# A change to a kernel

A Trainium2 kernel in raw Bass. Each change is traced through the code before it is run; then its result is given, and at the end why.

## The inputs

The reference program's inputs, by name, type and shape:

~~~text
x: float32 [8, 112, 256]
ctx_768: float32 [8, 375, 192]
g_xattn: float32 [1]
g_ffn: float32 [1]
L0_xattn_Wq: float32 [256, 256]
L0_xattn_bq: float32 [256]
L0_xattn_Wk: float32 [192, 256]
L0_xattn_bk: float32 [256]
L0_xattn_Wv: float32 [192, 256]
L0_xattn_bv: float32 [256]
L0_xattn_Wo: float32 [256, 256]
L0_xattn_bo: float32 [256]
L0_ffn_wg: float32 [256, 8]
L0_ffn_W: float32 [8, 256, 256]
L0_ffn_b: float32 [8, 256]
~~~

## The kernel

This version passes the check below. Parts that the changes do not touch are left out, as marked.

~~~python
from contextlib import ExitStack
import numpy as np
import concourse.bass as bass
from concourse import mybir
F32 = mybir.dt.float32
BF16 = mybir.dt.bfloat16
I32 = mybir.dt.int32
ALU = mybir.AluOpType
ACT = mybir.ActivationFunctionType
AX = mybir.AxisListType
B, NQ, D = 8, 112, 256
NK, DC = 375, 192
H, HD = 16, 16
E, CAP = 8, 112
SLOTS = E * CAP
EPS = 1e-5
SCALE = HD ** -0.5
KC = DC // 2
NCH = 3
CK = NK // NCH
G = H // 4
UNITS = G * NCH
HALF = UNITS // 2
KQ = NK + NQ
APART = 8
K_PART = (0, 0, 0, 1, 1, 2)
Q_PART = (0, 1, 2, 0, 1, 0)
NPROD = len(K_PART)
MAXROW = 128 - 2
LAID = 16 * 2 * NPROD
TWO_ONES = float(np.array([0x3F803F80], np.uint32).view(np.float32)[0])
FAR = 4096
RING = 3
ROW = 2 * D + 2
GATE, TOKEN, X1 = D, D + 1, D + 2
HEADS = ((0, 1), (2,), (3, 4), (5, 6), (7,), (8, 9), (10,), (11, 12), (13,), (14, 15), (), ())
LATE_HEADS = ((0, 1), (2, 3), (4, 5), (6, 7), (8, 9), (10,), (11, 12), (13,), (14, 15), (), (), ())
UNIT = tuple((n,) for n in range(UNITS))
TWO_UNITS = tuple((2 * n, 2 * n + 1) if n < HALF else () for n in range(UNITS))
LAST = B - 1
FIRST_OF_LAST = ((), (), (), (), (), (), (), (0,), (1,), (2, 3), (4,), (5,))
ROUTED = ((0, 6), (6, 7), (7, 8))
SENT = B - 1
def heads_in(t, n):
    return (HEADS if t + 2 < B else LATE_HEADS)[n]
def units_in(t, n):
    return (UNIT if t + 2 < B else TWO_UNITS)[n]
def build(nc, x, ctxT, gx, gf, wq, bq, wk, wv, wo, bo, wg, wT, be, out):
    slots = nc.dram_tensor("slots", (SLOTS, ROW), F32).ap()
    out_rows = out.rearrange("b n d -> (b n) d")
    with ExitStack() as stack:
        def sb(name, shape, dt=F32):
            return stack.enter_context(nc.sbuf_tensor(name, shape, dt))
        def ps(name, shape):
            return stack.enter_context(nc.psum_tensor(name, shape, F32))
        def sem(name):
            return stack.enter_context(nc.semaphore(name))
# ... lines 58 to 73 left out
        before = sb("before", [NQ, NQ], BF16)
# ... lines 75 to 92 left out
        q6 = q6_flat[:, :, :].rearrange("p r (h n) -> p r h n", n=NQ)
        v_sb = sb("v_sb", [128, RING, NCH, H, 32])
        nmax = sb("nmax", [NQ, H])
        mparts = sb("mparts", [NQ, 2, H], BF16)
        mrows = sb("mrows", [2 * H, NQ], BF16)
        last_mrows = sb("last_mrows", [H, 2, NQ], BF16)
        prob = sb("prob", [128, UNITS, 4 * NQ])
# ... lines 100 to 118 left out
        xin = sb("xin", [CAP, E, ROW])
        last_parts = mparts[:, :, :].rearrange("p j h -> p (j h)").rearrange("p (a j h) -> p a j h", a=2, j=2)
        bq_sb, bq_rest = prob[0:3, 0, 0:D], prob[0:3, 1, 0:D]
        bq_part = prob[0:3, 2, 0:D].bitcast(BF16).rearrange("p (j n) -> p j n", j=2)
# ... lines 123 to 125 left out
        xinT = [xnT[:, e, :, :] for e in range(E - 1)] + [xnT[:, B, :, :]]
        sc = [ps(f"sc{i}", [128, 512]) for i in range(2)]
        st = [ps(f"sT{i}", [128, 512]) for i in range(2)]
        pj = ps("pj", [128, 2, 512])
        pv = ps("pv", [128, 512])
        misc = ps("misc", [128, 512])
        s_x = sem("first_x_loaded")
        s_x12 = sem("x_1_2_loaded")
# ... lines 134 to 167 left out
        s_mp = sem("max_parts_ready")
        s_mT = sem("max_parts_in_psum")
        s_mrows = sem("max_rows_ready")
        s_mrow = sem("max_rows_laid")
        s_st = sem("scoresT_in_psum")
        s_p = sem("probs_ready")
# ... lines 174 to 179 left out
        s_op = sem("wo_product_in_psum")
        s_x1 = sem("x1_ready")
        s_stat2 = sem("variance_2_ready")
        s_rstd2 = sem("rstd_2_ready")
        s_xn2 = sem("xn2_ready")
# ... lines 185 to 197 left out
        s_place = sem("places_in_psum")
        s_slot = sem("slots_ready")
        s_empty = sem("empty_rows_ready")
        s_token = sem("token_numbers_ready")
# ... lines 202 to 220 left out
        def k_done(b):
            return 1 if b == 0 else 2 + b
        def q_done(b):
            return 2 + b
        def k_psum(b):
            return pj[:, :, 0:NK]
        def q_psum(b):
            if b == 0:
                return st[1][:, 0:2 * NQ].rearrange("p (m n) -> p m n", m=2)
            return pj[:, :, NK:KQ]
        def v_psum01(b):
            return (sc[0][0:CK, :] if b == 0 else pj[0:CK, 0, :]).rearrange(
                "p (c h d) -> p c h d", c=2, h=H)
        def v_psum2(b):
            return (sc[1][0:CK, 0:D] if b == 0 else pj[0:CK, 1, 0:D]).rearrange("p (h d) -> p h d", h=H)
        XN_TURNS = (((0, 1), st[0]), ((1, 3), misc), ((3, 5), st[0]), ((5, 7), st[1]), ((7, 8), misc))
        def logits_at(lo, hi):
            return misc[0:NQ, 448 + lo * E:448 + hi * E]
        def places_at(lo, hi):
            return misc[0:NQ, 256:256 + (hi - lo) * E]
        dense_banks = (st[0], st[1], pv, sc[0])
        block = stack.enter_context(nc.Block())
        @block.sync
        def _(sp):
            ctx_b = ctxT.rearrange("c p b n -> p b c n")
            def load_ctx(b):
                sp.dma_start(ctx_sb[0:KC, b % RING, :, :], ctx_b[:, b, :, :])\
                  .then_inc(s_ctx[b % RING], 16)
            def lay_keys(b, part):
                for j in range(NPROD):
                    if K_PART[j] == part:
                        sp.dma_start(k6[j:128:APART, b % RING, :, :], parts_k[:, b % 2, part, :, :])\
                          .then_inc(s_laid[b % RING], 16)
            def lay_queries(b, part):
                for j in range(NPROD):
                    if Q_PART[j] == part:
                        sp.dma_start(q6[j:128:APART, b % RING, :, :], parts_q[:, b % 2, part, :, :])\
                          .then_inc(s_laid[b % RING], 16)
# ... lines 259 to 264 left out
            def load_expert(e):
                sp.dma_start(wT_sb[:, e, :, :], wT[e].rearrange("c p f -> p c f")).then_inc(s_wT, 16)
# ... lines 267 to 285 left out
            for t in range(B + 1):
# ... lines 287 to 292 left out
                if t < LAST:
                    sp.wait_ge(s_mrows, t + 1)
                    sp.dma_start(q6[MAXROW:128, t % RING, :, :], mrows[:, :]).then_inc(s_mrow, 16)
                if 1 <= t and t + 2 < B:
                    sp.wait_ge(s_st, UNITS * t)
                    lay(t + 2)
# ... lines 299 to 308 left out
                if t == 6:
                    sp.wait_ge(s_x1, 6)
                    sp.dma_start(out_v[:, 0:6, :], rows[:, 0:6, X1:X1 + D]).then_inc(s_outx, 16)
            for part in range(2):
                sp.wait_ge(s_mrows, LAST + part + 1)
                sp.dma_start(q6[MAXROW:128, LAST % RING, part * 8:part * 8 + 8, :], last_mrows[:, part, :])\
                  .then_inc(s_mrow, 16)
            sp.wait_ge(s_x1, 7)
            sp.dma_start(out_v[:, 6, :], rows[:, 6, X1:X1 + D]).then_inc(s_outx, 16)
            sp.wait_ge(s_scat, 16 * SENT)
# ... lines 319 to 327 left out
        def _(pe):
            def turn_xn(n):
                (lo, hi), bank = XN_TURNS[n]
                pe.wait_ge(s_xn, hi)
                for b in range(lo, hi):
                    for c in range(2):
                        at = (2 * (b - lo) + c) * NQ
                        mm = pe.transpose(bank[:, at:at + NQ], xn[:, b, c * 128:(c + 1) * 128],
                                          ident[0:NQ, 0:NQ])
                mm.then_inc(s_xnT, 1)
            def project_k(b, m):
                if m == 0:
                    pe.wait_ge(s_ctx[b % RING], 16 * (b // RING + 1))
                    if b >= 1:
                        pe.wait_ge(s_rest, 2 * b)
                        pe.wait_ge(s_ve, 2 * (b - 1))
                for c in range(2):
                    mm = pe.matmul(pj[:, m, 0:NK], wk_sb[:, c, m * 128:(m + 1) * 128],
                                   ctx_sb[:, b % RING, c, :], start=(c == 0), stop=(c == 1))
                if b == 0 and m == 1:
                    mm.then_inc(s_kq, 1)
            def project_q(b, m):
                cols = slice(m * 128, (m + 1) * 128)
                at = q_psum(b)[:, m, :]
                for c in range(2):
                    pe.matmul(at, wq_sb[:, c, cols], xnT[:, b, c, :], start=(c == 0), stop=False)
                if b == 0:
                    mm = pe.matmul(at, bq_sb[0:1, cols], ones_row, start=False, stop=True)
                else:
                    mm = pe.matmul(at, bq_rows[:, cols], ones_b[:, :], start=False, stop=True)
                if m == 1:
                    mm.then_inc(s_kq, 1)
            def project_v(b, n):
                at = v_psum01(b)[:, n, :, :] if n < 2 else v_psum2(b)
                for c in range(2):
                    mm = pe.matmul(at.rearrange("p h d -> p (h d)"),
                                   ctx_sb[:, b % RING, c, n * CK:(n + 1) * CK], wv_sb[:, c, :],
                                   start=(c == 0), stop=(c == 1))
                if n >= 1:
                    mm.then_inc(s_v, 1)
            def scores(b, h):
                if h == 0:
                    pe.wait_ge(s_laid[b % RING], LAID * (b // RING + 1))
                if 16 * b + h >= 2:
                    pe.wait_ge(s_max, 16 * b + h - 1)
                if h == 0 and b > 0:
                    pe.wait_ge(s_mrows, b)
                pe.matmul(sc[h % 2][0:NQ, 0:NK], q6[0:MAXROW, b % RING, h, :], k6[0:MAXROW, b % RING, h, :],
                          start=True, stop=True).then_inc(s_sc, 1)
            def turn_max(b):
                pe.wait_ge(s_mp, b + 1)
                pe.matmul(sc[0][0:2 * H, 0:NQ], mparts[:, :, :].rearrange("p j h -> p (j h)"),
                          ident_b[:, :], start=True, stop=True).then_inc(s_mT, 1)
            def turn_last_max(part):
                pe.wait_ge(s_mp, LAST + part + 1)
                if part == 0:
                    pe.wait_ge(s_ve, 2 * B)
                pe.matmul(pj[0:H, part, 0:NQ], last_parts[:, part, :, :].rearrange("p j h -> p (j h)"),
                          ident_b[:, :], start=True, stop=True).then_inc(s_mT, 1)
            def scores_T(b, n):
                g, c = divmod(n, NCH)
                if n == 0:
                    pe.wait_ge(s_mrow, 16 * (b + 1))
                if b == LAST and n == HALF:
                    pe.wait_ge(s_mrow, 16 * (b + 2))
                if UNITS * b + n >= 2:
                    pe.wait_ge(s_p, UNITS * b + n - 1)
                for j in range(4):
                    h = 4 * g + j
                    mm = pe.matmul(st[n % 2][0:CK, j * NQ:(j + 1) * NQ],
                                   k6[:, b % RING, h, c * CK:(c + 1) * CK], q6[:, b % RING, h, :],
                                   start=True, stop=True)
                mm.then_inc(s_st, 1)
            def probs_v(b, n):
                g, c = divmod(n, NCH)
                pe.wait_ge(s_p, UNITS * b + n + 1)
                if n == 0:
                    pe.wait_ge(s_ve, 2 * b + 2)
                    if b == 0:
                        pe.wait_ge(s_vones, 1)
                    else:
                        pe.wait_ge(s_pvT, b)
                for j in range(4):
                    mm = pe.matmul(pv[32 * j:32 * j + 32, g * NQ:(g + 1) * NQ],
                                   v_sb[0:CK, b % RING, c, 4 * g + j, :],
                                   prob[0:CK, n, j * NQ:(j + 1) * NQ],
                                   start=(c == 0), stop=(c == NCH - 1), tile_position=(0, 32 * j))
                if n % HALF == HALF - 1:
                    mm.then_inc(s_pv, 1)
            def half_of_probs_v(b, part):
                for n in range(part * HALF, (part + 1) * HALF):
                    probs_v(b, n)
            def through_wo(b):
                pe.wait_ge(s_on, b + 1)
                for g in range(2):
                    mm = pe.matmul(misc[0:NQ, 0:D], onorm[:, g, :], wo_sb[:, g, :],
                                   start=(g == 0), stop=(g == 1))
                mm.then_inc(s_op, 1)
            def turn_xn2(b):
                pe.wait_ge(s_xn2, b + 1)
                for c in range(2):
                    mm = pe.transpose(misc[:, c * NQ:(c + 1) * NQ],
                                      rows[:, b, c * 128:(c + 1) * 128], ident[0:NQ, 0:NQ])
                mm.then_inc(s_x2T, 1)
            def logits(b):
                pe.wait_ge(s_x2Te, b + 1)
                for c in range(2):
                    mm = pe.matmul(logits_at(b, b + 1), x2T[:, b, c, :], wg_sb[:, c, :],
                                   start=(c == 0), stop=(c == 1))
                mm.then_inc(s_lg, 1)
            def places(n):
                lo, hi = ROUTED[n]
                pe.wait_ge(s_mask, n + 1)
                at = places_at(lo, hi)
                for b in range(hi - 1):
                    own_from = max(lo, b + 1)
                    pe.matmul(at[:, (own_from - lo) * E:], every[:, :],
                              maskb[:, b:b + 1, :].to_broadcast([NQ, hi - own_from, E]),
                              start=(b == 0), stop=False, skip_group_check=True)
                pe.matmul(at, before[:, :], maskb[:, lo:hi, :], start=False, stop=True,
                          skip_group_check=True).then_inc(s_place, 1)
            pe.wait_ge(s_wk, 16)
            pe.wait_ge(s_dconst, 1)
            project_k(0, 0)
            project_k(0, 1)
            pe.wait_ge(s_ident, 1)
            turn_xn(0)
            pe.wait_ge(s_wq, 32)
            pe.wait_ge(s_xnTe, 1)
            project_q(0, 0)
            project_q(0, 1)
            pe.wait_ge(s_wv, 16)
            for n in range(NCH):
                project_v(0, n)
            pe.wait_ge(s_cones, 2)
            project_k(1, 0)
            project_k(1, 1)
            turn_xn(1)
            pe.wait_ge(s_bq, 1)
            pe.wait_ge(s_xnTe, 2)
            project_q(1, 0)
            project_q(1, 1)
            pe.wait_ge(s_ve, 2)
            for t in range(B):
                if t == 1:
                    pe.wait_ge(s_wo, 16)
                    pe.wait_ge(s_wg, 16)
                for n in range(UNITS):
                    heads = heads_in(t, n)
                    for h in heads[0:1]:
                        scores(t, h)
                    if t + 2 < B:
                        if n in (0, 1):
                            project_k(t + 2, n)
                        if n in (2, 3):
                            if t == 0 and n == 2:
                                turn_xn(2)
                            if t == 0 and n == 3:
                                turn_xn(3)
                            if t == 1 and n == 2:
                                turn_xn(4)
                                pe.wait_ge(s_xnTe, len(XN_TURNS) - 1)
                            if t == 5 and n == 2:
                                pe.wait_ge(s_xnTe, len(XN_TURNS))
                            project_q(t + 2, n - 2)
                    if 2 <= t < LAST and n == 4:
                        through_wo(t - 2)
                    if t + 1 < B and n in (7, 8, 9):
                        if n == 7:
                            pe.wait_ge(s_rest, min(2 * t + 6, 2 * B))
                            pe.wait_ge(s_ve, 2 * t + 2)
                        project_v(t + 1, n - 7)
                    for h in heads[1:]:
                        scores(t, h)
                    if n == 0 and 2 <= t < LAST:
                        half_of_probs_v(t - 2, 1)
                    if 1 <= t < 6 and n == HALF:
                        half_of_probs_v(t - 1, 0)
                    if t >= 1:
                        for u in units_in(t, n):
                            scores_T(t - 1, u)
                    if t == LAST:
                        for u in FIRST_OF_LAST[n]:
                            scores_T(LAST, u)
                    if 2 <= t < LAST:
                        if n == 9:
                            turn_xn2(t - 2)
                        if n == 10:
                            logits(t - 2)
                    if t >= 6:
                        if n == 4:
                            half_of_probs_v(t - 1, 0)
                        if n == 7:
                            half_of_probs_v(t - 1, 1)
                        if n == 11:
                            through_wo(t - 1)
                    if t == LAST:
                        if n == 1:
                            turn_xn2(LAST - 2)
                        if n == 3:
                            logits(LAST - 2)
                        if n == 4:
                            turn_last_max(0)
                        if n == 5:
                            pe.wait_ge(s_tri, 2)
                            places(0)
                        if n == 9:
                            turn_last_max(1)
                    elif n == 10:
                        turn_max(t)
            turn_xn2(LAST - 1)
            for u in range(HALF, UNITS):
                scores_T(LAST, u)
                if u == HALF:
                    half_of_probs_v(LAST, 0)
                if u == HALF + 1:
                    logits(LAST - 1)
                if u == HALF + 4:
                    places(1)
            half_of_probs_v(LAST, 1)
            def turn_expert(e):
                pe.wait_ge(s_xin[e], 16)
                if e >= 2:
                    pe.wait_ge(s_xinTe, e - 1)
                for c in range(2):
                    mm = pe.transpose(sc[e % 2][:, c * CAP:(c + 1) * CAP],
                                      xin[:, e, c * 128:(c + 1) * 128], ident[0:CAP, 0:CAP])
                mm.then_inc(s_xinT, 1)
# ... lines 556 to 563 left out
            def dense(n):
                for c in range(2):
                    mm = pe.matmul(dense_banks[n][0:NQ, :], x2T[:, B - 1, c, :],
                                   wT_sb[:, 2 * n:2 * n + 2, c, :], start=(c == 0), stop=(c == 1))
                mm.then_inc(s_dense, 1)
            pe.wait_ge(s_wT, 16 * E)
            pe.wait_ge(s_slot, 2)
            turn_expert(0)
            turn_expert(1)
# ... lines 573 to 579 left out
            product(3)
            turn_xn2(LAST)
            turn_expert(5)
            product(4)
            logits(LAST)
            turn_expert(6)
            product(5)
# ... lines 587 to 589 left out
            pe.wait_ge(s_mix, 1)
            pe.transpose(misc[0:E, 0:NQ], mix[:, :], ident[0:NQ, 0:NQ]).then_inc(s_mixT, 1)
            product(7)
            dense(0)
            pe.wait_ge(s_mixTe, 1)
            pe.wait_ge(s_be8, 16)
            pe.matmul(misc[0:NQ, 0:D], mixT[:, :], be8, start=True, stop=True).then_inc(s_bias, 1)
            for n in range(1, 4):
                dense(n)
        @block.scalar
        def _(act):
            act.dma_start(x_sb[:, 0, :], x[0, :, :]).then_inc(s_x, 16)
            act.dma_start(wq_sb[:, :, :], wq.rearrange("c p n -> p c n")).then_inc(s_wq, 16)
            act.dma_start(bq_sb, bq[0, :].partition_broadcast(3)).then_inc(s_wq, 16)
            def leave(dst, src, signal):
                nc.scalar.activation(dst, src, ACT.Copy).then_inc(signal, 1)
            def leave_xnT(n):
                (lo, hi), bank = XN_TURNS[n]
                act.wait_ge(s_xnT, n + 1)
                leave(xnT[:, lo:hi, :, :].rearrange("p b c n -> p (b c n)"),
                      bank[:, 0:2 * (hi - lo) * NQ], s_xnTe)
            def leave_hi_k(b):
                act.wait_ge(s_kq, k_done(b))
                if b >= 2:
                    act.wait_ge(s_laid[(b - 2) % RING], LAID * ((b - 2) // RING + 1))
                leave(parts_k[:, b % 2, 0, :, :], k_psum(b), s_hi)
            def leave_hi_q(b):
                act.wait_ge(s_kq, q_done(b))
                leave(parts_q[:, b % 2, 0, :, :], q_psum(b), s_hi)
            def leave_mid_k(b):
                act.wait_ge(s_rest, 2 * b + 1)
                leave(parts_k[:, b % 2, 1, :, :], rest_k[:, :, :], s_mid)
            def leave_mid_q(b):
                act.wait_ge(s_rest, 2 * b + 2)
                leave(parts_q[:, b % 2, 1, :, :], rest_q[:, :, :], s_mid)
            def leave_v01(b):
                act.wait_ge(s_v, 2 * b + 1)
                if b >= RING:
                    act.wait_ge(s_pv, 2 * (b - RING) + 2)
                leave(v_sb[0:CK, b % RING, 0:2, :, 0:HD], v_psum01(b), s_ve)
            def leave_v2(b):
                act.wait_ge(s_v, 2 * b + 2)
                leave(v_sb[0:CK, b % RING, 2, :, 0:HD], v_psum2(b), s_ve)
            def probs(b, n):
                act.wait_ge(s_st, UNITS * b + n + 1)
                if b >= 1:
                    act.wait_ge(s_pv, 2 * (b - 1) + n // HALF + 1)
                nc.scalar.activation(prob[0:CK, n, :], st[n % 2][0:CK, 0:4 * NQ], ACT.Exp,
                                     scale=SCALE).then_inc(s_p, 1)
            def leave_max_rows(b):
                act.wait_ge(s_mT, b + 1)
                if b >= 1:
                    act.wait_ge(s_mrow, 16 * b)
                leave(mrows[:, :], sc[0][0:2 * H, 0:NQ], s_mrows)
            def leave_last_max(part):
                act.wait_ge(s_mT, LAST + part + 1)
                leave(last_mrows[:, part, :], pj[0:H, part, 0:NQ], s_mrows)
            def lay_queries_0(part, ready):
                act.wait_ge(ready, 2)
                for j in range(NPROD):
                    if Q_PART[j] == part:
                        act.dma_start(q6[j:128:APART, 0, :, :], parts_q[:, 0, part, :, :])\
                          .then_inc(s_laid[0], 16)
            def leave_x2T(b):
                act.wait_ge(s_x2T, b + 1)
                leave(x2T[:, b, :, :].rearrange("p c n -> p (c n)"), misc[:, 0:2 * NQ], s_x2Te)
            def router_exp(n):
                lo, hi = ROUTED[n]
                act.wait_ge(s_shift, n + 1)
                nc.scalar.activation(expd[:, lo:hi, :], shifted[:, lo:hi, :], ACT.Exp).then_inc(s_exp, 1)
            leave_xnT(0)
            leave_hi_k(0)
            leave_hi_q(0)
            leave_mid_k(0)
            act.wait_ge(s_pad, 2)
            lay_queries_0(0, s_hi)
            leave_mid_q(0)
            leave_v01(0)
            leave_v2(0)
            lay_queries_0(1, s_mid)
            lay_queries_0(2, s_lo)
            leave_xnT(1)
            leave_hi_k(1)
            leave_hi_q(1)
            leave_mid_k(1)
            leave_mid_q(1)
            act.wait_ge(s_gate, 32)
            nc.scalar.activation(tanh_sb[:, :], gate_sb[:, :], ACT.Tanh).then_inc(s_tanh, 1)
            for t in range(B):
                for n in range(UNITS):
                    if t == 0 and n == 2:
                        leave_xnT(2)
                    if t == 0 and n == 3:
                        leave_xnT(3)
                    if t == 1 and n == 2:
                        leave_xnT(4)
                    if t >= 1:
                        for u in units_in(t, n):
                            probs(t - 1, u)
                    if t == LAST:
                        for u in FIRST_OF_LAST[n]:
                            probs(LAST, u)
                    if t + 2 < B:
                        if n == 4:
                            leave_hi_k(t + 2)
                            leave_hi_q(t + 2)
                        if n == 6:
                            leave_mid_k(t + 2)
                            leave_mid_q(t + 2)
                    if 2 <= t < LAST and n == 9:
                        leave_x2T(t - 2)
                    if t == LAST:
                        if n == 1:
                            leave_x2T(LAST - 2)
                        if n == 4:
                            leave_last_max(0)
                            router_exp(0)
                        if n == 9:
                            leave_last_max(1)
                    if t + 1 < B:
                        if n == 9:
                            leave_v01(t + 1)
                        if n == 10:
                            leave_v2(t + 1)
                            leave_max_rows(t)
            for u in range(HALF, UNITS):
                probs(LAST, u)
                if u == HALF:
                    leave_x2T(LAST - 1)
                if u == HALF + 3:
                    router_exp(1)
            def leave_expert(e):
                act.wait_ge(s_xinT, e + 1)
                leave(xinT[e].rearrange("p c n -> p (c n)"), sc[e % 2][:, 0:2 * CAP], s_xinTe)
            for e in range(4):
                leave_expert(e)
            leave_expert(4)
            leave_x2T(LAST)
            leave_expert(5)
            leave_expert(6)
            router_exp(2)
            leave_expert(7)
            act.wait_ge(s_mixT, 1)
            leave(mixT[:, :], misc[0:E, 0:NQ], s_mixTe)
        @block.vector
        def _(dve):
            chained = [0]
            def link(ins):
                chained[0] += 1
                ins.then_inc(s_chain, 1)
                dve.wait_ge(s_chain, chained[0])
# ... lines 741 to 747 left out
            def normalise(n, lo, hi):
                dve.wait_ge(s_rstd, n + 1)
                for b in range(lo, hi):
                    nc.vector.scalar_tensor_tensor(xn[:, b, :], x_sb[:, b, :], mv1[:, b, 0:1],
                                                   rs1[:, b:b + 1].to_broadcast([NQ, D]),
                                                   ALU.subtract, ALU.mult).then_inc(s_xn, 1)
            def rest_of_k(b):
                dve.wait_ge(s_hi, 1 if b == 0 else 2 * b + 2)
                if b >= 1:
                    dve.wait_ge(s_lo, 2 * b)
                nc.vector.tensor_tensor(rest_k[:, :, :], k_psum(b), parts_k[:, b % 2, 0, :, :],
                                        ALU.subtract).then_inc(s_rest, 1)
            def rest_of_q(b):
                dve.wait_ge(s_hi, 2 * b + 2)
                nc.vector.tensor_tensor(rest_q[:, :, :], q_psum(b), parts_q[:, b % 2, 0, :, :],
                                        ALU.subtract).then_inc(s_rest, 1)
            def take_max(b, h):
                dve.wait_ge(s_sc, 16 * b + h + 1)
                nc.vector.tensor_reduce(nmax[:, h:h + 1], sc[h % 2][0:NQ, 0:NK], axis=AX.X, op=ALU.max,
                                        negate=True).then_inc(s_max, 1)
            def split_max(b):
                dve.wait_ge(s_max, 16 * (b + 1))
                if b >= 1:
                    dve.wait_ge(s_mT, b)
                nc.vector.tensor_copy(mparts[:, 0, :], nmax[:, :]).then_inc(s_mhi, 1)
                dve.wait_ge(s_mhi, b + 1)
                nc.vector.tensor_tensor(mparts[:, 1, :], nmax[:, :], mparts[:, 0, :], ALU.subtract)\
                    .then_inc(s_mp, 1)
            def split_last_max(part):
                these = slice(part * 8, part * 8 + 8)
                dve.wait_ge(s_max, 16 * LAST + 8 * (part + 1))
                if part == 0:
                    dve.wait_ge(s_mT, LAST)
                nc.vector.tensor_copy(last_parts[:, part, 0, :], nmax[:, these]).then_inc(s_mhi, 1)
                dve.wait_ge(s_mhi, LAST + part + 1)
                nc.vector.tensor_tensor(last_parts[:, part, 1, :], nmax[:, these], last_parts[:, part, 0, :],
                                        ALU.subtract).then_inc(s_mp, 1)
            def split_query_bias():
                dve.wait_ge(s_wq, 32)
                link(nc.vector.tensor_copy(bq_part[:, 0, :], bq_sb))
                link(nc.vector.tensor_tensor(bq_rest, bq_sb, bq_part[:, 0, :], ALU.subtract))
                link(nc.vector.tensor_copy(bq_part[:, 1, :], bq_rest))
                dve.wait_ge(s_bqz, 1)
                link(nc.vector.tensor_tensor(bq_rows[0:3, :], bq_rest, bq_part[:, 1, :], ALU.subtract))
                link(nc.vector.tensor_copy(bq_rows[0:2, :], bq_part[0:2, 1, :]))
                nc.vector.tensor_copy(bq_rows[0:1, :], bq_part[0:1, 0, :]).then_inc(s_bq, 1)
            turned = pvT[:, :].rearrange("p (k i) -> p k i", i=32)
            blocks = NQ * G // 32
            def turn_heads(b):
                dve.wait_ge(s_pv, 2 * b + 2)
                nc.vector.transpose(pvT[:, :], pv[:, 0:G * NQ]).then_inc(s_pvT, 1)
            def invert_sums(b):
                dve.wait_ge(s_pvT, b + 1)
                nc.vector.reciprocal(rden[:, :], turned[:, :, HD]).then_inc(s_rden, 1)
            def scale_heads(b):
                dve.wait_ge(s_rden, b + 1)
                nc.vector.tensor_tensor(
                    onT[:, :].rearrange("p (k s d) -> p s k d", s=2, d=HD),
                    pvT[:, :].rearrange("p (s k i) -> p s k i", s=2, i=32)[:, :, :, 0:HD],
                    rden[:, :].rearrange("p (s k) -> p s k", s=2).unsqueeze(3)
                              .to_broadcast([128, 2, blocks // 2, HD]), ALU.mult).then_inc(s_onT, 1)
            def turn_back(b):
                dve.wait_ge(s_onT, b + 1)
                nc.vector.transpose(onorm[:, :, :].rearrange("p g n -> p (g n)"), onT[:, :])\
                    .then_inc(s_on, 1)
            def normalise_heads(b):
                turn_heads(b)
                invert_sums(b)
                scale_heads(b)
                turn_back(b)
            def add_x(b):
                dve.wait_ge(s_op, b + 1)
                nc.vector.scalar_tensor_tensor(rows[:, b, X1:X1 + D], misc[0:NQ, 0:D], tanh_sb[:, 0:1],
                                               x_sb[:, b, :], ALU.mult, ALU.add).then_inc(s_x1, 1)
            def sums_2(b):
                dve.wait_ge(s_x1, b + 1)
                nc.vector.bn_stats(st2[:, b, :], rows[:, b, X1:X1 + D]).then_inc(s_bn2, 1)
            def variance_2(b):
                dve.wait_ge(s_bn2, b + 1)
                nc.vector.bn_aggr(mv2[:, b, :], st2[:, b, :]).then_inc(s_stat2, 1)
            def normalise_2(b):
                dve.wait_ge(s_rstd2, b - 5)
                nc.vector.tensor_scalar(rows[:, b, 0:D], rows[:, b, X1:X1 + D], mv2[:, b, 0:1],
                                        rs2[:, b:b + 1], ALU.subtract, ALU.mult).then_inc(s_xn2, 1)
            def top_expert(n):
                lo, hi = ROUTED[n]
                lg = logits_at(lo, hi).rearrange("p (b e) -> p b e", e=E)
                each = [NQ, hi - lo, E]
                dve.wait_ge(s_lg, hi)
                link(nc.vector.tensor_reduce(lmax[:, lo:hi], lg, axis=AX.X, op=ALU.max))
                top = lmax[:, lo:hi].unsqueeze(2).to_broadcast(each)
                nc.vector.tensor_tensor(shifted[:, lo:hi, :], lg, top, ALU.subtract).then_inc(s_shift, 1)
                link(nc.vector.tensor_tensor(hit[:, lo:hi, :], lg, top, ALU.is_equal))
                link(nc.vector.scalar_tensor_tensor(cand[:, lo:hi, :], hit[:, lo:hi, :], -float(E),
                                                    expert_no[:, lo:hi, :], ALU.mult, ALU.add))
                link(nc.vector.tensor_reduce(idx[:, lo:hi], cand[:, lo:hi, :], axis=AX.X, op=ALU.min))
                nc.vector.tensor_tensor(maskb[:, lo:hi, :], cand[:, lo:hi, :],
                                        idx[:, lo:hi].unsqueeze(2).to_broadcast(each), ALU.is_equal)\
                    .then_inc(s_mask, 1)
            def gates(n):
                lo, hi = ROUTED[n]
                dve.wait_ge(s_exp, n + 1)
                link(nc.vector.tensor_reduce(esum[:, lo:hi], expd[:, lo:hi, :], axis=AX.X, op=ALU.add))
                link(nc.vector.reciprocal(esum[:, lo:hi], esum[:, lo:hi]))
                link(nc.vector.tensor_scalar(rows[:, lo:hi, GATE], esum[:, lo:hi], tanh_sb[:, 1:2], None,
                                             ALU.mult))
# ... lines 854 to 859 left out
            def assign(n):
                lo, hi = ROUTED[n]
                nc.vector.tensor_scalar(first[:, lo:hi], idx[:, lo:hi], float(E), float(CAP),
                                        ALU.add, ALU.mult)
                find_places(n)
                nc.vector.tensor_scalar(lost[:, lo:hi], place[:, lo:hi], float(CAP), float(FAR),
                                        ALU.is_ge, ALU.mult)
                link(nc.vector.tensor_tensor(slotf[:, lo:hi], first[:, lo:hi], place[:, lo:hi], ALU.add))
                nc.vector.tensor_tensor(slot[:, lo:hi], slotf[:, lo:hi], lost[:, lo:hi], ALU.add)\
                    .then_inc(s_slot, 1)
            def weigh_last():
                b = B - 1
# ... lines 872 to 885 left out
            rest_of_q(0)
            dve.wait_ge(s_x12, 16)
            statistics(1, 3)
            dve.wait_ge(s_xrest, 16)
            statistics(3, B)
            normalise(1, 1, 3)
            split_query_bias()
            rest_of_k(1)
            rest_of_q(1)
            for t in range(B):
                for n in range(UNITS):
                    heads = heads_in(t, n)
                    for h in heads[0:1]:
                        take_max(t, h)
                    if t == 0 and n == 0:
                        normalise(2, 3, B)
                    if 2 <= t < LAST:
                        if n == 1:
                            turn_heads(t - 2)
                        if n == 2:
                            invert_sums(t - 2)
                        if n == 3:
                            turn_back(t - 2)
                        if n == 6:
                            if t == 2:
                                dve.wait_ge(s_xbo, 1)
                            add_x(t - 2)
                        if n == 7:
                            sums_2(t - 2)
                    if t + 2 < B and n == 5:
                        rest_of_k(t + 2)
                    for h in heads[1:]:
                        take_max(t, h)
                    if 2 <= t < LAST:
                        if n == 2:
                            scale_heads(t - 2)
                        if n == 7:
                            variance_2(t - 2)
                    if t + 2 < B and n == 5:
                        rest_of_q(t + 2)
                    if t == 0 and n == 7:
                        dve.wait_ge(s_tanh, 1)
                        dve.wait_ge(s_bo, 16)
                        nc.vector.tensor_scalar(tbo[:, :], bo_sb[:, :], tanh_sb[:, 0:1], None, ALU.mult)\
                            .then_inc(s_tbo, 1)
                    if t >= 6:
                        if n == 8:
                            turn_heads(t - 1)
                            invert_sums(t - 1)
                        if n == 9:
                            scale_heads(t - 1)
                            turn_back(t - 1)
                        if n == 10:
                            add_x(t - 1)
                            sums_2(t - 1)
                            variance_2(t - 1)
                    if t == LAST:
                        if n == 3:
                            split_last_max(0)
                            dve.wait_ge(s_eno, 1)
                            dve.wait_ge(s_token, 1)
                            top_expert(0)
                        if n == 5:
                            gates(0)
                            assign(0)
                        if n == 8:
                            split_last_max(1)
                    elif n == 9:
                        split_max(t)
            normalise_2(LAST - 1)
            top_expert(1)
            gates(1)
            assign(1)
            dve.wait_ge(s_be, 16)
            def add_bias(e):
                dve.wait_ge(s_xin[e], 16)
                dve.wait_ge(s_xinx[e], 16)
                nc.vector.scalar_tensor_tensor(yb[:, e, :], be_sb[:, e, :], xin[:, e, GATE:GATE + 1],
                                               xin[:, e, X1:X1 + D], ALU.mult, ALU.add).then_inc(s_yb, 1)
            def result(e):
                dve.wait_ge(s_yb, e + 1)
                dve.wait_ge(s_y, e + 1)
                nc.vector.scalar_tensor_tensor(res[:, e, :], pj[0:CAP, e % 2, 0:D],
                                               xin[:, e, GATE:GATE + 1], yb[:, e, :],
                                               ALU.mult, ALU.add).then_inc(s_res, 1)
            normalise_heads(LAST)
            add_bias(0)
            add_bias(1)
            add_x(LAST)
            sums_2(LAST)
            variance_2(LAST)
            result(0)
            normalise_2(LAST)
# ... lines 979 to 991 left out
            dve.wait_ge(s_bias, 1)
            link(nc.vector.tensor_tensor(last[:, :], misc[0:NQ, 0:D], rows[:, B - 1, X1:X1 + D], ALU.add))
            for e in range(E):
                dve.wait_ge(s_dense, e // 2 + 1)
# ... lines 996 to 1002 left out
        def _(pool):
            chained = [0]
            def link(ins):
                chained[0] += 1
                ins.then_inc(s_pchain, 1)
                pool.wait_ge(s_pchain, chained[0])
            def rstd(ve, mv, rs, lo, hi):
                link(nc.gpsimd.tensor_scalar(ve[:, lo:hi], mv[:, lo:hi, 1], EPS, None, ALU.add))
                return nc.gpsimd.tensor_tensor(rs[:, lo:hi], ve[:, lo:hi], half[:, lo:hi], ALU.pow)
            def first_rstd(n, lo, hi):
                pool.wait_ge(s_stat, n + 1)
                rstd(ve1, mv1, rs1, lo, hi).then_inc(s_rstd, 1)
            def lo_k(b):
                pool.wait_ge(s_mid, 2 * b + 1)
                nc.gpsimd.tensor_tensor(parts_k[:, b % 2, 2, :, :], rest_k[:, :, :],
                                        parts_k[:, b % 2, 1, :, :], ALU.subtract).then_inc(s_lo, 1)
            def lo_q(b):
                pool.wait_ge(s_mid, 2 * b + 2)
                nc.gpsimd.tensor_tensor(parts_q[:, b % 2, 2, :, :], rest_q[:, :, :],
                                        parts_q[:, b % 2, 1, :, :], ALU.subtract).then_inc(s_lo, 1)
            def normalise_2(b):
                pool.wait_ge(s_stat2, b + 1)
                link(rstd(ve2, mv2, rs2, b, b + 1))
                nc.gpsimd.tensor_scalar(rows[:, b, 0:D], rows[:, b, X1:X1 + D], mv2[:, b, 0:1],
                                        rs2[:, b:b + 1], ALU.subtract, ALU.mult).then_inc(s_xn2, 1)
            def scatter(lo, hi):
                for b in range(lo, hi):
                    nc.gpsimd.indirect_dma_start(
                        slots, bass.IndirectOffsetOnAxis(ap=slot[:, b:b + 1], axis=0), rows[:, b, :],
                        None, bounds_check=SLOTS - 1, oob_is_err=False).then_inc(s_scat, 16)
# ... lines 1033 to 1054 left out
            for t in range(B):
# ... lines 1056 to 1082 left out
                if t == 7:
                    pool.wait_ge(s_cleared, 16)
                    pool.wait_ge(s_slot, 1)
                    scatter(*ROUTED[0])
            pool.wait_ge(s_stat2, B - 1)
            rstd(ve2, mv2, rs2, B - 2, B - 1).then_inc(s_rstd2, 1)
            pool.wait_ge(s_slot, 2)
            scatter(*ROUTED[1])
            pool.wait_ge(s_stat2, B)
# ... lines 1092 to 1100 left out
def kernel(x, ctx_768, g_xattn, g_ffn, L0_xattn_Wq, L0_xattn_bq, L0_xattn_Wk, L0_xattn_bk,
# ... lines 1102 to 1105 left out
    def by_dim(w):
        w = np.asarray(w)
        lead = w.shape[:-1]
        return w.reshape(*lead, H // 2, 2, HD).transpose(*range(len(lead)), -2, -1, -3).reshape(*lead, D)
    def with_bias(w, b):
        laid = np.zeros((2, 128, D), w.dtype)
        laid[:, 0:KC, :] = w.reshape(2, KC, D)
        laid[1, KC, :] = b
        return laid
# ... lines 1115 to 1130 left out
    args = [nc.dram_tensor(n, a.shape, mybir.dt.from_np(a.dtype), kind="ExternalInput").ap()
            for n, a in arrays.items()]
    args.append(nc.dram_tensor("out", (B, NQ, D), F32, kind="ExternalOutput").ap())
# ... lines 1134 to 1136 left out
~~~

## The check

Each version is built for the chip and then run in the instruction-level simulator with its race detector on. The run must end, and the outputs must be finite and agree with the reference within bounds. A version can fail by a data race, a semaphore race, a deadlock, NaN or inf, wrong values, a read of memory that it has not written, or a refusal by the build. The simulator fills memory that was never written with NaN and refuses most reads of bytes that still belong to an earlier tile. The race detector takes semaphore waits and drains, with what follows from them, as order. Queue order serves between TensorE's matmuls and transposes, except in the row-tile case below; on another engine it does not order a compute instruction's write after an earlier compute instruction's read, whatever the distance. It also counts as data races, when nothing orders them, two engines on one PSUM bank and 32-partition quadrant, reads included; two matmuls from different row tiles of one tiling mode into one bank and quadrant; and two Pool instructions in which different Q7 cores both read or both write the same 16 partitions, the cores being counted from each operand's start partition. A wait on an engine's compute instruction covers its earlier compute instructions. Most reads of SBUF or PSUM bytes last written under another tensor's name are refused, padding included.

## Change 1, to the kernel above

~~~diff
--- before.py
+++ after.py
@@ -35,6 +35,10 @@
 GATE, TOKEN, X1 = D, D + 1, D + 2
 HEADS = ((0, 1), (2,), (3, 4), (5, 6), (7,), (8, 9), (10,), (11, 12), (13,), (14, 15), (), ())
 LATE_HEADS = ((0, 1), (2, 3), (4, 5), (6, 7), (8, 9), (10,), (11, 12), (13,), (14, 15), (), (), ())
+K_AT, Q_AT, V_AT = (0, 1), (2, 3), (7, 8, 9)
+PV_AT, WO_AT, X2T_AT, LOGITS_AT, MAX_AT = (0, 6), 4, 0, 3, 11
+HI_AT, MID_AT, VE_AT, X2E_AT = (4, 4), (6, 6), (9, 10), 1
+REST_AT, TURN_AT, SUMS_AT, SCALE_AT, BACK_AT, ADD_AT, STAT_AT, SPLIT_AT = (5, 5), 1, 2, 2, 3, 6, (7, 7), 9
 UNIT = tuple((n,) for n in range(UNITS))
 TWO_UNITS = tuple((2 * n, 2 * n + 1) if n < HALF else () for n in range(UNITS))
 LAST = B - 1
@@ -238,6 +242,7 @@
             return misc[0:NQ, 448 + lo * E:448 + hi * E]
         def places_at(lo, hi):
             return misc[0:NQ, 256:256 + (hi - lo) * E]
+        turned_max = misc[0:2 * H, 256:256 + NQ]
         dense_banks = (st[0], st[1], pv, sc[0])
         block = stack.enter_context(nc.Block())
         @block.sync
@@ -370,13 +375,13 @@
                     pe.wait_ge(s_laid[b % RING], LAID * (b // RING + 1))
                 if 16 * b + h >= 2:
                     pe.wait_ge(s_max, 16 * b + h - 1)
-                if h == 0 and b > 0:
-                    pe.wait_ge(s_mrows, b)
                 pe.matmul(sc[h % 2][0:NQ, 0:NK], q6[0:MAXROW, b % RING, h, :], k6[0:MAXROW, b % RING, h, :],
                           start=True, stop=True).then_inc(s_sc, 1)
             def turn_max(b):
                 pe.wait_ge(s_mp, b + 1)
-                pe.matmul(sc[0][0:2 * H, 0:NQ], mparts[:, :, :].rearrange("p j h -> p (j h)"),
+                if b >= 2:
+                    pe.wait_ge(s_x1, b - 1)
+                pe.matmul(turned_max, mparts[:, :, :].rearrange("p j h -> p (j h)"),
                           ident_b[:, :], start=True, stop=True).then_inc(s_mT, 1)
             def turn_last_max(part):
                 pe.wait_ge(s_mp, LAST + part + 1)
@@ -477,31 +482,35 @@
                     for h in heads[0:1]:
                         scores(t, h)
                     if t + 2 < B:
-                        if n in (0, 1):
-                            project_k(t + 2, n)
-                        if n in (2, 3):
-                            if t == 0 and n == 2:
+                        for m in range(2):
+                            if n == K_AT[m]:
+                                project_k(t + 2, m)
+                        if n == Q_AT[0]:
+                            if t == 0:
                                 turn_xn(2)
-                            if t == 0 and n == 3:
                                 turn_xn(3)
-                            if t == 1 and n == 2:
+                            if t == 1:
                                 turn_xn(4)
                                 pe.wait_ge(s_xnTe, len(XN_TURNS) - 1)
-                            if t == 5 and n == 2:
+                            if t == 5:
                                 pe.wait_ge(s_xnTe, len(XN_TURNS))
-                            project_q(t + 2, n - 2)
-                    if 2 <= t < LAST and n == 4:
+                        for m in range(2):
+                            if n == Q_AT[m]:
+                                project_q(t + 2, m)
+                    if 2 <= t < LAST and n == WO_AT:
                         through_wo(t - 2)
-                    if t + 1 < B and n in (7, 8, 9):
-                        if n == 7:
+                    if t + 1 < B:
+                        if n == V_AT[0]:
                             pe.wait_ge(s_rest, min(2 * t + 6, 2 * B))
                             pe.wait_ge(s_ve, 2 * t + 2)
-                        project_v(t + 1, n - 7)
+                        for c in range(NCH):
+                            if n == V_AT[c]:
+                                project_v(t + 1, c)
                     for h in heads[1:]:
                         scores(t, h)
-                    if n == 0 and 2 <= t < LAST:
+                    if n == PV_AT[0] and 2 <= t < LAST:
                         half_of_probs_v(t - 2, 1)
-                    if 1 <= t < 6 and n == HALF:
+                    if 1 <= t < 6 and n == PV_AT[1]:
                         half_of_probs_v(t - 1, 0)
                     if t >= 1:
                         for u in units_in(t, n):
@@ -509,22 +518,28 @@
                     if t == LAST:
                         for u in FIRST_OF_LAST[n]:
                             scores_T(LAST, u)
-                    if 2 <= t < LAST:
-                        if n == 9:
-                            turn_xn2(t - 2)
-                        if n == 10:
-                            logits(t - 2)
+                    if 3 <= t and n == X2T_AT:
+                        pe.wait_ge(s_mrows, t)
+                        turn_xn2(t - 3)
+                    if 3 <= t and n == LOGITS_AT:
+                        logits(t - 3)
+                    if t < LAST and n == MAX_AT:
+                        turn_max(t)
                     if t >= 6:
                         if n == 4:
                             half_of_probs_v(t - 1, 0)
                         if n == 7:
                             half_of_probs_v(t - 1, 1)
                         if n == 11:
+                            if t == LAST:
+                                pe.wait_ge(s_slot, 1)
+                            else:
+                                pe.wait_ge(s_mrows, t + 1)
                             through_wo(t - 1)
                     if t == LAST:
-                        if n == 1:
+                        if n == 3:
                             turn_xn2(LAST - 2)
-                        if n == 3:
+                        if n == 4:
                             logits(LAST - 2)
                         if n == 4:
                             turn_last_max(0)
@@ -533,8 +548,6 @@
                             places(0)
                         if n == 9:
                             turn_last_max(1)
-                    elif n == 10:
-                        turn_max(t)
             turn_xn2(LAST - 1)
             for u in range(HALF, UNITS):
                 scores_T(LAST, u)
@@ -636,11 +649,6 @@
                     act.wait_ge(s_pv, 2 * (b - 1) + n // HALF + 1)
                 nc.scalar.activation(prob[0:CK, n, :], st[n % 2][0:CK, 0:4 * NQ], ACT.Exp,
                                      scale=SCALE).then_inc(s_p, 1)
-            def leave_max_rows(b):
-                act.wait_ge(s_mT, b + 1)
-                if b >= 1:
-                    act.wait_ge(s_mrow, 16 * b)
-                leave(mrows[:, :], sc[0][0:2 * H, 0:NQ], s_mrows)
             def leave_last_max(part):
                 act.wait_ge(s_mT, LAST + part + 1)
                 leave(last_mrows[:, part, :], pj[0:H, part, 0:NQ], s_mrows)
@@ -677,11 +685,10 @@
             nc.scalar.activation(tanh_sb[:, :], gate_sb[:, :], ACT.Tanh).then_inc(s_tanh, 1)
             for t in range(B):
                 for n in range(UNITS):
-                    if t == 0 and n == 2:
+                    if t == 0 and n == Q_AT[0]:
                         leave_xnT(2)
-                    if t == 0 and n == 3:
                         leave_xnT(3)
-                    if t == 1 and n == 2:
+                    if t == 1 and n == Q_AT[0]:
                         leave_xnT(4)
                     if t >= 1:
                         for u in units_in(t, n):
@@ -690,16 +697,18 @@
                         for u in FIRST_OF_LAST[n]:
                             probs(LAST, u)
                     if t + 2 < B:
-                        if n == 4:
+                        if n == HI_AT[0]:
                             leave_hi_k(t + 2)
+                        if n == HI_AT[1]:
                             leave_hi_q(t + 2)
-                        if n == 6:
+                        if n == MID_AT[0]:
                             leave_mid_k(t + 2)
+                        if n == MID_AT[1]:
                             leave_mid_q(t + 2)
-                    if 2 <= t < LAST and n == 9:
-                        leave_x2T(t - 2)
+                    if 3 <= t and n == X2E_AT:
+                        leave_x2T(t - 3)
                     if t == LAST:
-                        if n == 1:
+                        if n == 3:
                             leave_x2T(LAST - 2)
                         if n == 4:
                             leave_last_max(0)
@@ -707,11 +716,10 @@
                         if n == 9:
                             leave_last_max(1)
                     if t + 1 < B:
-                        if n == 9:
+                        if n == VE_AT[0]:
                             leave_v01(t + 1)
-                        if n == 10:
+                        if n == VE_AT[1]:
                             leave_v2(t + 1)
-                            leave_max_rows(t)
             for u in range(HALF, UNITS):
                 probs(LAST, u)
                 if u == HALF:
@@ -773,6 +781,11 @@
                 dve.wait_ge(s_mhi, b + 1)
                 nc.vector.tensor_tensor(mparts[:, 1, :], nmax[:, :], mparts[:, 0, :], ALU.subtract)\
                     .then_inc(s_mp, 1)
+            def leave_max_rows(b):
+                dve.wait_ge(s_mT, b + 1)
+                if b >= 1:
+                    dve.wait_ge(s_mrow, 16 * b)
+                nc.vector.tensor_copy(mrows[:, :], turned_max).then_inc(s_mrows, 1)
             def split_last_max(part):
                 these = slice(part * 8, part * 8 + 8)
                 dve.wait_ge(s_max, 16 * LAST + 8 * (part + 1))
@@ -900,28 +913,28 @@
                     if t == 0 and n == 0:
                         normalise(2, 3, B)
                     if 2 <= t < LAST:
-                        if n == 1:
+                        if n == TURN_AT:
                             turn_heads(t - 2)
-                        if n == 2:
+                        if n == SUMS_AT:
                             invert_sums(t - 2)
-                        if n == 3:
+                        if n == BACK_AT:
                             turn_back(t - 2)
-                        if n == 6:
+                        if n == ADD_AT:
                             if t == 2:
                                 dve.wait_ge(s_xbo, 1)
                             add_x(t - 2)
-                        if n == 7:
+                        if n == STAT_AT[0]:
                             sums_2(t - 2)
-                    if t + 2 < B and n == 5:
+                    if t + 2 < B and n == REST_AT[0]:
                         rest_of_k(t + 2)
                     for h in heads[1:]:
                         take_max(t, h)
                     if 2 <= t < LAST:
-                        if n == 2:
+                        if n == SCALE_AT:
                             scale_heads(t - 2)
-                        if n == 7:
+                        if n == STAT_AT[1]:
                             variance_2(t - 2)
-                    if t + 2 < B and n == 5:
+                    if t + 2 < B and n == REST_AT[1]:
                         rest_of_q(t + 2)
                     if t == 0 and n == 7:
                         dve.wait_ge(s_tanh, 1)
@@ -935,10 +948,6 @@
                         if n == 9:
                             scale_heads(t - 1)
                             turn_back(t - 1)
-                        if n == 10:
-                            add_x(t - 1)
-                            sums_2(t - 1)
-                            variance_2(t - 1)
                     if t == LAST:
                         if n == 3:
                             split_last_max(0)
@@ -950,8 +959,14 @@
                             assign(0)
                         if n == 8:
                             split_last_max(1)
-                    elif n == 9:
+                    elif n == SPLIT_AT:
                         split_max(t)
+                    if n == MAX_AT and t < LAST:
+                        leave_max_rows(t)
+                    if t >= 6 and n == 11:
+                        add_x(t - 1)
+                        sums_2(t - 1)
+                        variance_2(t - 1)
             normalise_2(LAST - 1)
             top_expert(1)
             gates(1)
~~~

### Trace

**Step 1, the hunks.**
- Constants name the slots `n` of each action. `X2T_AT`=0, `LOGITS_AT`=3, `X2E_AT`=1 and `MAX_AT`=11 are real moves.
- `turned_max` is misc[0:32, 256:368], replacing sc[0] as target of `turn_max`.
- `scores` loses its `s_mrows` wait. `turn_max` gains an `s_x1` wait.
- PE loop: `turn_xn(3)` moves from n=3 to n=2. `turn_xn2(t-3)` runs at n=0 and `logits(t-3)` at n=3, for t≥3. `turn_max` runs at n=11. The late `through_wo(t-1)` gains waits. At t=7, `turn_xn2(5)` moves to n=3 and `logits(5)` to n=4.
- ACT: `leave_max_rows` is removed, `leave_x2T(t-3)` runs at n=1, and `leave_xnT(3)` moves to n=2.
- DVE: `leave_max_rows` is added at n=11. The late `add_x(t-1)`, `sums_2` and `variance_2` move from n=10 to n=11, after it.

**Step 2, operands and columns.** misc is one 512-column fp32 bank. `through_wo` takes 0:256, `turned_max` 256:368, logits 448:512, `places` 256 up to 304. The DVE copy goes from PSUM to the bf16 `mrows` in SBUF, both of which the engine may access. `turn_max` has start=True. The Trainium skill's PSUM page says this clears written-bits over the bank and quadrant, not data. Every two-matmul group in misc is issued back to back on PE, so none is open when `turn_max` issues. Stored logits survive.

**Step 3, does removing the wait in `scores` expose sc[0]?** `turn_max` no longer writes sc[0], and `scores` still waits `s_max`, 16b+h-1, which covers the take_max two heads back. The q6 rows from `MAXROW` on are outside `q6[0:MAXROW]`. The removed wait guarded only the old use.

**Step 4, did ACT's role in `s_mrows` carry other orders?** scores_T(0,0) at t=1 writes st[0], which leave_xnT(2) reads on ACT; formerly the `s_mrow` chain passed through ACT. At t=1, n=0, project_k(3,0) comes first and waits `s_ve, 2 * (b - 1)` = 4. That is leave_v2(1), which ACT issues after leave_xnT(2) and (3). The order survives.

**Step 5, `turn_xn(3)` at n=2.** It writes st[1], where q_psum(0) was read by rest_of_q(0). Before it scores(0,3) waits `s_max` ≥ 2, and DVE ran rest_of_q(0) ahead of take_max(0,1). The needed `s_xn` ≥ 7 comes from normalise(2,3,B) at DVE n=0, which does not depend on this PE slot.

**Step 6, early trips on misc.** At t=0, leave_xnT(1) was awaited by `s_xnTe` ≥ 2. At t=1, turn_xn(4) writes misc after DVE's leave_max_rows(0): scores(1,3) at n=2 waits `s_max` ≥ 18, take_max(1,1), later on DVE than that copy. turn_max(1) follows leave_xnT(4), since scores_T(0,4) needs `s_p` ≥ 3, and probs(0,2) comes after leave_xnT(4) on ACT only if slot n=2 runs them so: the code has `leave_xnT(4)` before `probs(t - 1, u)`, so it does.

**Step 7, a middle trip, t=4.** turn_xn2(1) at n=0 waits `s_mrows` ≥ 4, leave_max_rows(3), behind add_x(1) (t=3, n=6) on DVE. leave_x2T(1) is awaited in logits(1) by `s_x2Te` ≥ 2. through_wo(2) at n=4 waits `s_on` ≥ 3. turn_max(4) waits `s_x1` ≥ 3, which is add_x(2). leave_max_rows(4) awaits `s_mT` ≥ 5. Every pair on the bank is ordered.

**Step 8, t=6, n=11.** PE issues turn_max(6) with `s_x1` ≥ 5, satisfied by add_x(4) at n=6. Then come `s_mrows` ≥ 7 and through_wo(5). DVE runs leave_max_rows(6), then add_x(5), which waits `s_op` ≥ 6 and reads misc[0:112, 0:256]. There is no circular wait: leave_max_rows precedes add_x, and turn_max precedes the `s_mrows` wait.

**Step 9, t=7, n=0: what orders turn_xn2(4) after add_x(5)?** The lines are
`pe.wait_ge(s_mrows, t)` and `turn_xn2(t - 3)`.
The transposes write misc[:, 0:224], the columns and bank add_x(5) is reading. Waits met by PE after through_wo(5):
- scores(7,0) needs `s_max` ≥ 111 and scores(7,1) needs 112. The latter is take_max(6,15), at t=6, n=8 by `LATE_HEADS`, before add_x(5). The first take_max after add_x(5) is the 113th, demanded only by scores(7,2) at n=1.
- `s_laid` concerns DMAs of keys and queries of batch 7, not this read.
- scores_T(6,0) needs `s_mrow` ≥ 112: the SP DMA that follows `s_mrows` ≥ 7. Among printed SP lines, the `s_x1` ≥ 6 wait stands after that DMA. The `s_p` waits of scores_T(6,0) and (6,1) reach 72, probs(5,11) on ACT, which needs no add_x(5).
- `s_mrows` ≥ 7 is the leave_max_rows(6) copy, one instruction before add_x(5) on DVE.
- `s_xn2` ≥ 5 is Pool's normalise_2(4), whose own wait is `s_stat2` ≥ 5: variance_2(4), DVE t=6, n=7.

None covers add_x(5). In the earlier version turn_xn2(4) was at t=6, n=9, before through_wo(5), and the next misc write, turn_xn2(5), needed `s_xn2` ≥ 6 and thus add_x(5). The new place has lost that order. SP lines 287 to 292 and Pool lines 1056 to 1082 are left out; nothing printed puts the missing order in them.

**Step 10, t=7 for a hang.** DVE at n=3 does split_last_max(0), then top_expert(0), waiting `s_lg` ≥ 6, now raised by logits(5) at PE n=4. Before that, scores(7,9) needs `s_max` ≥ 120, and take_max(7,7) at DVE n=3 is the 120th. half_of_probs_v(6,0) needs `s_p` through probs(6,5), at ACT n=2. logits(5) needs leave_x2T(5) at ACT n=3. All are reachable. places(0) waits `s_mask`, gates and assign follow, and the n=11 `s_slot` ≥ 1 comes from assign(0) at n=5. The loop ends.

**Step 11, weighing.** No hang, illegal operand or unwritten read turns up. The standing fault is PE's turn_xn2(4) writing misc against DVE's add_x(5) reading the same columns, with no semaphore between them. The detector goes by semaphore order, so the luck of a slow `mrows` DMA does not excuse it; the PSUM page also calls same-bank, same-quadrant access by two engines a collision. The forecast is a data race, with some doubt for the unprinted SP and Pool lines.

Verdict before the run: it fails with a data race (chance of passing: 9 in 100).

### Result

The version failed with a data race.

~~~text
PsumBankConflict: PSUM bank conflict (core 0): PE WRITE(misc) and the earlier DVE READ(misc) both use PSUM bank 7, partitions 0-31, and nothing orders them: the earlier instruction is DVE instruction #224 and engine PE is only synchronized with DVE instructions through #223.
Prior Instruction I-2828 : DVE TensorScalarPtr wait:S[wo_product_in_psum]>=6 out=[dt.float32@rows_set+2828:[[4112, 112], [1, 256]]] in=[dt.float32@misc_set:[[512, 112], [1, 256]], dt.float32@tanh_sb_set:[[2, 112], [1, 1]], dt.float32@x_sb_set+1280:[[2048, 112], [1, 256]]] op0=AluOpType.mult reverse0=False op1=AluOpType.add reverse1=False apply_transpose=False is_tensor_scalar_addr=False is_scalar_tensor_tensor=True is_tensor_tensor_scan=False negate_second_output=False  update:S[x1_ready]++1
Current Instruction I-1522 :  PE Matmult wait:S[xn2_ready]>=5 out=[dt.float32@misc_set:[[512, 128], [1, 112]]] in=[dt.float32@ident_set:[[128, 112], [1, 112]], dt.float32@rows_set+2056:[[4112, 112], [1, 128]]] start_tensor_calc=True stop_tensor_calc=True is_transpose=True tile_size=(128, 128) tile_position=(0, 0) 
~~~

## Trying a fix

Step 9 found this fault: DVE #224, waiting `wo_product_in_psum` >= 6, is add_x(5); #223 is leave_max_rows(6), which `s_mrows` >= 7 covers. PE's `xn2_ready` >= 5 transpose is turn_xn2(4). At `LAST` the moved turn needs `s_x1` >= 6 directly, placed just before it.

~~~diff
--- before.py
+++ after.py
@@ -521,4 +521,6 @@
                     if 3 <= t and n == X2T_AT:
                         pe.wait_ge(s_mrows, t)
+                        if t == LAST:
+                            pe.wait_ge(s_x1, LAST - 1)
                         turn_xn2(t - 3)
                     if 3 <= t and n == LOGITS_AT:
~~~

The sixth `s_x1` increment is add_x(5), so both transposes follow its read of misc. It cannot deadlock there: PE issued turn_max(6) and through_wo(5) at t=6, all that DVE needs from PE for that add. At t=3 to 6, add_x(t-3) precedes the copy that `s_mrows` counts. Later PE writes of misc are ordered by `s_x2Te`, `s_mask`, `s_slot`, `s_xn2`, `s_mix` and `s_mixTe`. The left-out SP and Pool lines and a fault hidden at t=7 remain the risk. Chance of passing: 88 in 100.

The patched version passed the check.

The passing run bears out the forecast and shows no second fault behind the first; the patched version was not run on a chip. The patch cures the fault: `s_x1` at `LAST - 1` is the increment of the last reader itself. `turn_xn2(4)` now follows `add_x(5)`, and PE instructions behind the wait follow it too. `s_mrows` at that place is now redundant for t=7.

## Why change 1 failed

The rule that decides is the check's: two engines on one PSUM bank and 32-partition quadrant need an order, and a semaphore wait orders only through the instruction whose increment it counts. In the first kernel PE's own queue held the transposes ahead of the product that `add_x(5)` reads.

The Trainium skill's PSUM page says such an overlap on a chip raises `PSUM_COLLISION` and corrupts reads. Here the columns overlap too, so a chip is exposed; the `s_mrow` DMA wait in between makes overlap unlikely in time (not run).

The trace in hindsight. The forecast of a data race was right, and step 9 decided it: it named the pair and checked each wait before the write. Its numbers hold on a recount.

Step 9 rested partly on left-out SP and Pool lines; the message settles that nothing there supplied the order. Step 10's finding of no hang fits the patched version, which keeps those lines and ran to its end.

To carry over. When a PSUM write moves later past another engine's access to the same bank and quadrant, find which increments the waits before it count. At least one must come from that access or from an instruction ordered after it; an increment from the instruction just before the access is not enough.
